# A change to a kernel

A Trainium2 kernel in Tile. Each change is traced through the code before it is run; then its result is given, and at the end why.

## The reference

~~~python
import numpy as np
import jax
import jax.numpy as jnp
def _softmax(x, axis=-1):
    return jax.nn.softmax(x, axis=axis)
def _gelu(x):
    return jax.nn.gelu(x, approximate=True)
def _silu(x):
    return jax.nn.silu(x)
def _sigmoid(x):
    return jax.nn.sigmoid(x)
def _layernorm(x, axis=-1, eps=1e-05):
    m = jnp.mean(x, axis=axis, keepdims=True)
    v = jnp.var(x, axis=axis, keepdims=True)
    return (x - m) / jnp.sqrt(v + eps)
def _scatter_add(tgt, idx, src, axis=0):
    return tgt.at[idx].add(src)
def _segment_sum(src, seg, n):
    return jax.ops.segment_sum(src, seg, n)
kernel_name = 'mk_adaln_ffn_d1_seqx_r2_4aee00'
def setup_inputs(seed: int=0):
    np.random.seed(seed)
    _w = jnp.asarray
    def _rec_inputs():
        import jax
        import jax.numpy as jnp
        _rk = jax.random.key(seed)
        x = -0.000125 + 0.9999 * jax.random.normal(jax.random.fold_in(_rk, 1), (4, 1024, 1024), jnp.float32)
        _lenS = 1024 - jax.random.randint(jax.random.fold_in(_rk, 7), (4,), 0, max(1, 1024 // 4) + 1, jnp.int32)
        _lenS2 = 1024 - jax.random.randint(jax.random.fold_in(_rk, 8), (4,), 0, max(1, 1024 // 4) + 1, jnp.int32)
        fside_BxSxS_0 = -1.52775e-05 + 0.999936 * jax.random.normal(jax.random.fold_in(_rk, 11), (4, 1024, 1024), jnp.float32)
        cond_512 = -5.03954e-05 + 1.00559 * jax.random.normal(jax.random.fold_in(_rk, 12), (4, 256), jnp.float32)
        return (x, fside_BxSxS_0, cond_512)
    x, fside_BxSxS_0, cond_512 = _rec_inputs()
    def _L0_cond_setup():
        import jax, jax.numpy as jnp
        from jax import lax
        import numpy as np
        B, T, C, TD = (8, 1024, 1024, 256)
        def _bi_wkv(r, k, v, w, u, time_emb):
            tf = jax.nn.sigmoid(jnp.sum(time_emb, axis=-1))[:, None, None]
            decay = jnp.exp(-jnp.exp(w.astype(jnp.float32)))[None, :] * (0.5 + 0.5 * tf[:, :, 0])
            kf = k.astype(jnp.float32)
            vf = v.astype(jnp.float32)
            ek = jnp.exp(jnp.minimum(kf, 30.0))
            ekv = ek * vf
            def step(carry, x):
                a, b = carry
                ekv_t, ek_t = x
                a = a * decay + ekv_t
                b = b * decay + ek_t
                return ((a, b), (a, b))
            ekv_t = jnp.swapaxes(ekv, 0, 1)
            ek_t = jnp.swapaxes(ek, 0, 1)
            init = (jnp.zeros_like(decay), jnp.zeros_like(decay))
            _, (nf, df) = lax.scan(step, init, (ekv_t, ek_t))
            _, (nb, db) = lax.scan(step, init, (ekv_t, ek_t), reverse=True)
            nf = jnp.swapaxes(nf, 0, 1)
            df = jnp.swapaxes(df, 0, 1)
            nb = jnp.swapaxes(nb, 0, 1)
            db = jnp.swapaxes(db, 0, 1)
            euk = jnp.exp(jnp.minimum(u.astype(jnp.float32)[None, None, :] + kf, 30.0))
            num = nf + nb - ekv + euk * vf
            den = df + db - ek + euk
            base = jax.nn.sigmoid(r.astype(jnp.float32)) * (num / jnp.maximum(den, 1e-08))
            out = base * (0.8 + 0.2 * tf)
            return out.astype(r.dtype)
        key = jax.random.key(seed)
        ks = jax.random.split(key, 6)
        return {'r': jax.random.normal(ks[0], (B, T, C), dtype=jnp.float32), 'k': jax.random.normal(ks[1], (B, T, C), dtype=jnp.float32), 'v': jax.random.normal(ks[2], (B, T, C), dtype=jnp.float32), 'w': jax.random.normal(ks[3], (C,), dtype=jnp.float32), 'u': jax.random.normal(ks[4], (C,), dtype=jnp.float32), 'time_emb': jax.random.normal(ks[5], (B, TD), dtype=jnp.float32)}
    _L0_cond_all = _L0_cond_setup()
    _L0_cond_in = {k: v for k, v in _L0_cond_all.items() if k in ('w', 'u')}
    del _L0_cond_all
    def _L0_ffn_setup():
        import jax, jax.numpy as jnp
        import numpy as np
        B, L, D = (4, 2048, 1024)
        DF = 4 * D
        CAPACITY_RATIO = 0.5
        key = jax.random.key(seed)
        ks = jax.random.split(key, 4)
        s = 0.02
        return {'x': jax.random.normal(ks[0], (B, L, D), dtype=jnp.float32), 'w_r': jax.random.normal(ks[1], (D,), dtype=jnp.float32) * s, 'b_r': jnp.zeros((), dtype=jnp.float32), 'w1': jax.random.normal(ks[2], (D, DF), dtype=jnp.float32) * s, 'b1': jnp.zeros((DF,), dtype=jnp.float32), 'w2': jax.random.normal(ks[3], (DF, D), dtype=jnp.float32) * s, 'b2': jnp.zeros((D,), dtype=jnp.float32)}
    _L0_ffn_all = _L0_ffn_setup()
    _L0_ffn_in = {k: v for k, v in _L0_ffn_all.items() if k in ('w_r', 'b_r', 'w1', 'b1', 'w2', 'b2')}
    del _L0_ffn_all
    return {'x': x, 'fside_BxSxS_0': fside_BxSxS_0, 'cond_512': cond_512, 'L0_cond_w': _L0_cond_in['w'], 'L0_cond_u': _L0_cond_in['u'], 'L0_ffn_w_r': _L0_ffn_in['w_r'], 'L0_ffn_b_r': _L0_ffn_in['b_r'], 'L0_ffn_w1': _L0_ffn_in['w1'], 'L0_ffn_b1': _L0_ffn_in['b1'], 'L0_ffn_w2': _L0_ffn_in['w2'], 'L0_ffn_b2': _L0_ffn_in['b2']}
def reference(x, fside_BxSxS_0, cond_512, L0_cond_w, L0_cond_u, L0_ffn_w_r, L0_ffn_b_r, L0_ffn_w1, L0_ffn_b1, L0_ffn_w2, L0_ffn_b2):
    import jax
    import jax.numpy as jnp
    def _L0_cond_ref(r, k, v, w, u, time_emb):
        import jax, jax.numpy as jnp
        from jax import lax
        import numpy as np
        B, T, C, TD = (8, 1024, 1024, 256)
        def _bi_wkv(r, k, v, w, u, time_emb):
            tf = jax.nn.sigmoid(jnp.sum(time_emb, axis=-1))[:, None, None]
            decay = jnp.exp(-jnp.exp(w.astype(jnp.float32)))[None, :] * (0.5 + 0.5 * tf[:, :, 0])
            kf = k.astype(jnp.float32)
            vf = v.astype(jnp.float32)
            ek = jnp.exp(jnp.minimum(kf, 30.0))
            ekv = ek * vf
            def step(carry, x):
                a, b = carry
                ekv_t, ek_t = x
                a = a * decay + ekv_t
                b = b * decay + ek_t
                return ((a, b), (a, b))
            ekv_t = jnp.swapaxes(ekv, 0, 1)
            ek_t = jnp.swapaxes(ek, 0, 1)
            init = (jnp.zeros_like(decay), jnp.zeros_like(decay))
            _, (nf, df) = lax.scan(step, init, (ekv_t, ek_t))
            _, (nb, db) = lax.scan(step, init, (ekv_t, ek_t), reverse=True)
            nf = jnp.swapaxes(nf, 0, 1)
            df = jnp.swapaxes(df, 0, 1)
            nb = jnp.swapaxes(nb, 0, 1)
            db = jnp.swapaxes(db, 0, 1)
            euk = jnp.exp(jnp.minimum(u.astype(jnp.float32)[None, None, :] + kf, 30.0))
            num = nf + nb - ekv + euk * vf
            den = df + db - ek + euk
            base = jax.nn.sigmoid(r.astype(jnp.float32)) * (num / jnp.maximum(den, 1e-08))
            out = base * (0.8 + 0.2 * tf)
            return out.astype(r.dtype)
        return _bi_wkv(r, k, v, w, u, time_emb)
    def _L0_ffn_ref(x, w_r, b_r, w1, b1, w2, b2):
        import jax, jax.numpy as jnp
        import numpy as np
        B, L, D = (4, 2048, 1024)
        DF = 4 * D
        CAPACITY_RATIO = 0.5
        b, l, d = x.shape
        k = int(l * CAPACITY_RATIO)
        scores = jnp.einsum('bld,d->bl', x, w_r) + b_r
        _, idx = jax.lax.top_k(scores, k)
        x_sel = jnp.take_along_axis(x, idx[:, :, None], axis=1)
        h = jax.nn.gelu(jnp.einsum('bkd,df->bkf', x_sel, w1) + b1)
        out_sel = jnp.einsum('bkf,fd->bkd', h, w2) + b2
        batch_ix = jnp.arange(b)[:, None]
        out = jnp.zeros_like(x).at[batch_ix, idx].set(out_sel)
        return out
    x = x + _L0_ffn_ref(_L0_cond_ref(x, fside_BxSxS_0, fside_BxSxS_0, L0_cond_w, L0_cond_u, cond_512), L0_ffn_w_r, L0_ffn_b_r, L0_ffn_w1, L0_ffn_b1, L0_ffn_w2, L0_ffn_b2)
    return x
_drawn_inputs = setup_inputs
def setup_inputs(seed=0):
    import zlib
    import numpy as np
    out = dict(_drawn_inputs(seed))
    spreads = {'L0_ffn_b1': (0.0, 0.1), 'L0_ffn_b2': (0.0, 0.1)}
    factors = {}
    for name, (base, spread) in spreads.items():
        noise = np.random.default_rng([zlib.crc32(name.encode()), seed]).standard_normal(out[name].shape)
        drawn = base * np.exp(spread * noise) if base else spread * noise
        out[name] = jnp.asarray(drawn.astype(out[name].dtype))
    for name, factor in factors.items():
        out[name] = (out[name] * factor).astype(out[name].dtype)
    return out
~~~

## The kernel

This version passes the check below. Parts that the changes do not touch are left out, as marked.

~~~python
from contextlib import ExitStack
from itertools import chain
import numpy as np
import concourse.bass as bass
import concourse.tile as tile
from concourse import bass_isa, mybir
from concourse.masks import make_identity
from concourse._compat import with_exitstack
F32 = mybir.dt.float32
F16 = mybir.dt.float16
BF16 = mybir.dt.bfloat16
I32 = mybir.dt.int32
AF = mybir.ActivationFunctionType
ALU = mybir.AluOpType
AX = mybir.AxisListType
PSUM = bass.MemoryType.PSUM
DRAM = bass.MemoryType.DRAM
B, T, C, F, TD = 4, 1024, 1024, 4096, 256
K = T // 2
P = 128
NT = T // P
NC = C // P
NF = F // P
NS = K // P
G = 2
FG = NF // G
FAST, FAST1 = 2, 3
SEVEN = (1, 2, 6, 7, 5, 4, 3)
NP = FG // 2
E30 = float(np.exp(np.float32(30.0)))
@with_exitstack
def adaln_ffn(ctx, tc, x, f, cond, cw, cu, w_r, b_r, w1, b1, w2, b2, out):
    nc = tc.nc
    V, A, PE, PL, SP = nc.vector, nc.scalar, nc.tensor, nc.gpsimd, nc.sync
    const = ctx.enter_context(tc.tile_pool(name="const", bufs=1))
    sm = ctx.enter_context(tc.tile_pool(name="sm", bufs=2))
    dram = ctx.enter_context(tc.tile_pool(name="dram", bufs=1, space=DRAM))
    wpool = ctx.enter_context(tc.tile_pool(name="wpool", bufs=4))
    early = ExitStack()
    rawp = early.enter_context(tc.tile_pool(name="rawp", bufs=3, side="right"))
    first = ExitStack()
    pp1 = first.enter_context(tc.tile_pool(name="pp1", bufs=1))
    pp2 = first.enter_context(tc.tile_pool(name="pp2", bufs=2))
    pq = first.enter_context(tc.tile_pool(name="pq", bufs=1, space=PSUM))
    x_rows = x.rearrange("b t c -> (b t) c")
    out_rows = out.rearrange("b t c -> (b t) c")
    yscr = [dram.tile([T, C], F32, name=f"yscr{b}") for b in range(B)]
    w1s = [dram.tile([P, 4096], F16, name=f"w1s{i}") for i in range(16)]
    w2s = [dram.tile([P, 4096], F16, name=f"w2s{i}") for i in range(16)]
    w1t = [dram.tile([P, 4096], F16, name=f"w1t{i}") for i in range(16)]
    w2t = [dram.tile([P, 4096], F16, name=f"w2t{i}") for i in range(16)]
    ident = const.tile([P, P], F32, name="ident")
    make_identity(nc, ident)
    ones = const.tile([P, P], F32, name="ones")
    PL.memset(ones, 1.0)
    iota = const.tile([P, K], F16, name="iota")
    PL.iota(iota, pattern=[[1, K]], base=0, channel_multiplier=0, allow_small_or_imprecise_dtypes=True)
    tok = const.tile([P, NT], F16, name="tok")
    PL.iota(tok, pattern=[[P, NT]], base=0, channel_multiplier=1, allow_small_or_imprecise_dtypes=True)
    after = const.tile([P, T], mybir.dt.int8, name="after")
# ... lines 61 to 64 left out
    behind = const.tile([P, NT], F32, name="behind")
    PL.iota(behind, pattern=[[-P, NT]], base=T - 1, channel_multiplier=-1, allow_small_or_imprecise_dtypes=True)
    one = const.tile([P, 1], F16, name="one")
    PL.memset(one, 1.0)
    ngd = const.tile([P, 2], F32, name="ngd")
    PL.memset(ngd[:, 0:1], -1e-8)
    PL.memset(ngd[:, 1:2], 1e-8)
    junk_a = const.tile([P, T], BF16, name="junk_a")
    junk_v = const.tile([P, K], BF16, name="junk_v")
    cols = const.tile([P, NF + 2 * NC], F32, name="cols")
# ... lines 75 to 77 left out
    small = pp1.tile([NF + 2 * NC, P], F32, name="small")
    cnd = pp1.tile([P, B * TD // P], F32, name="cnd")
    own = const.tile([P, B], F32, name="own")
    wr_b = const.tile([P, C], F32, name="wr_b")
    b2_b = const.tile([P, C], F32, name="b2_b")
    br_b = const.tile([P, 1], F32, name="br_b")
    def small_inputs():
        A.dma_start(out=small[0:NF, :], in_=b1.rearrange("(a p) -> a p", p=P))
        A.dma_start(out=small[NF : NF + NC, :], in_=cw.rearrange("(a p) -> a p", p=P))
        A.dma_start(out=small[NF + NC : NF + 2 * NC, :], in_=cu.rearrange("(a p) -> a p", p=P))
        A.dma_start(out=cnd, in_=cond.rearrange("b (q t) -> (b q) t", t=B * TD // P))
        PL.affine_select(own, ones[:, 0:B], pattern=[[-P // B, B]], compare_op=ALU.is_ge, fill=0.0, base=0, channel_multiplier=1)
        PL.affine_select(own, own, pattern=[[P // B, B]], compare_op=ALU.is_gt, fill=0.0, base=P // B, channel_multiplier=-1)
    def wide_inputs():
        SP.dma_start(out=wr_b, in_=w_r.rearrange("(o c) -> o c", o=1).to_broadcast([P, C]))
        SP.dma_start(out=br_b, in_=b_r.rearrange("(o c) -> o c", o=1).to_broadcast([P, 1]))
    def step(gen):
        return next(gen, "end") if gen is not None else "end"
    def pow2_scale(dst, src, name, room=0):
        t = sm.tile([P, 1], I32, name=f"pw_t{name}", tag="pw_t")
        e = sm.tile([P, 2], I32, name=f"pw_e{name}", tag="pw_e")
        V.tensor_scalar(t, src.bitcast(I32), 23, None, ALU.logical_shift_right)
        V.tensor_scalar(t, t, 1, None, ALU.add)
        V.tensor_scalar(t, t, 1, None, ALU.logical_shift_right)
        V.tensor_scalar(e[:, 0:1], t, -1, 205 - room, ALU.mult, ALU.add)
        V.tensor_scalar(e[:, 1:2], t, 49 + room, None, ALU.add)
        V.tensor_scalar(dst.bitcast(I32), e, 23, None, ALU.logical_shift_left)
    def sum_all(dst, src):
        r = sm.tile([P, 1], F32, name="sa_r")
        V.tensor_reduce(r, src, AX.X, ALU.add)
        ps = pm.tile([P, 1], F32, name="sa_ps", tag="pm")
        PE.matmul(ps, ones, r, start=True, stop=True)
        V.tensor_copy(dst, ps)
    dec = const.tile([P, B, NC], F32, name="dec")
    gain = const.tile([P, B, NC], F32, name="gain")
    start = const.tile([P, B, NC], F32, name="start")
    ngc = const.tile([P, B], F32, name="ngc")
    b1n = const.tile([P, 1], F32, name="b1n")
    sums = []
    def first_sums():
        r = sm.tile([P, 2], F32, name="sa_r2", bufs=1)
        for i, (_, src) in enumerate(sums):
            V.tensor_reduce(r[:, i : i + 1], src, AX.X, ALU.add)
        yield
        ps = pq.tile([P, 2], F32, name="sa_ps2", tag="kps0")
        PE.matmul(ps, ones, r, start=True, stop=True)
        for i, (dst, _) in enumerate(sums):
            V.tensor_copy(dst, ps[:, i : i + 1])
    def decays():
        psm = pq.tile([P, NF + 2 * NC], F32, name="psm", tag="num")
        PE.transpose(psm, small, ident[0 : NF + 2 * NC, 0 : NF + 2 * NC])
        V.tensor_copy(cols, psm)
        part = const.tile([P, 1], F32, name="part")
        V.tensor_reduce(part, cnd, AX.X, ALU.add)
        V.tensor_scalar(own, own, part, None, ALU.mult)
        dw = const.tile([P, NC], F32, name="dw")
# ... lines 134 to 136 left out
        csum = pq.tile([P, B], F32, name="csum", tag="den", bufs=2)
        PE.matmul(csum, ones, own, start=True, stop=True)
        tf = const.tile([P, B], F32, name="tf")
        A.activation(tf, csum, AF.Tanh, scale=0.5)
        dsc = const.tile([P, B], F32, name="dsc")
# ... lines 142 to 148 left out
        b1s = sm.tile([P, 1], F32, name="b1s", bufs=1)
# ... lines 150 to 152 left out
    def gains():
        d, c = dec.rearrange("p b n -> p (b n)"), gain.rearrange("p b n -> p (b n)")
        dn = sm.tile([P, B * NC], F32, name="dn", bufs=1)
        V.tensor_scalar(dn, d, 1.0, -1.0, ALU.subtract, ALU.mult)
        V.scalar_tensor_tensor(c, d, 1.0, dn, ALU.add, ALU.mult)
        V.tensor_scalar(c, c, 2.0**-40, None, ALU.max)
        V.reciprocal(dn, c)
        V.tensor_tensor(start.rearrange("p b n -> p (b n)"), d, dn, ALU.mult)
    w1r = w1.rearrange("(kc p) (i c) -> i p kc c", p=P, c=2 * P)
    w2r = w2.rearrange("(i a p) (h c) -> h i p a c", p=P, a=4, h=2)
    frob = [[const.tile([P, 1], F32, name=f"frob{k}{g}") for g in range(G)] for k in range(2)]
    wsc = [[const.tile([P, 2], F32, name=f"wsc{k}{g}") for g in range(G)] for k in range(2)]
    NCH = 16 // G
    def wload(k, i, name, q=SP, pool=None):
        raw = (pool or rawp).tile([P, 2048], F32, name=f"{name}{k}_{i}", tag="big" if pool else "raw")
        if k == 0:
            q.dma_start(out=raw.rearrange("p (a c) -> p a c", a=8), in_=w1r[i])
        else:
            q.dma_start(out=raw.rearrange("p (a c) -> p a c", a=4), in_=w2r[i % 2, i // 2])
        return raw
    def weight_stats(k, g):
        st = const.tile([P, NCH], F32, name=f"st{k}{g}")
# ... lines 175 to 187 left out
    def pin(ins):
        tc.keep_in_program_order(ins)
    state = [dict() for _ in range(B)]
    def cond_tile(b, ct):
        st = state[b]
        if ct == 0:
            st["scp"] = sm.tile([P, NT, NC], F32, name="scp")
            st["sqp"] = sm.tile([P, NC], F32, name="sqp")
# ... lines 196 to 199 left out
        def load():
            v["fk"] = cp2.tile([P, NT, P], F32, name="fk", tag="fk")
            SP.dma_start(out=v["fk"], in_=f[b].rearrange("(n p) c -> p n c", p=P)[:, :, cs])
            v["xs"] = cp2.tile([P, NT, P], F32, name="xs", bufs=3)
            SP.dma_start(out=v["xs"], in_=x[b].rearrange("(n p) c -> p n c", p=P)[:, :, cs])
        def s0():
            v["kps"] = kps = pc.tile([P, T], F32, name="kps", tag="pc")
            for n in range(NT):
                PE.transpose(kps[:, n * P : (n + 1) * P], v["fk"][:, n, :], ident)
        def exps():
            v["ek"] = cp1.tile([P, T], F32, name="ek")
            v["eu"] = cp1.tile([P, T], F32, name="eu")
            pin(A.activation(v["ek"], v["kps"], AF.Exp))
            pin(A.activation(v["eu"], v["kps"], AF.Exp, bias=uc[:, ct : ct + 1]))
        def s1():
            V.tensor_scalar(v["ek"], v["ek"], E30, gain[:, b, ct : ct + 1], ALU.min, ALU.mult)
            v["ekv"] = cp1.tile([P, T], F32, name="ekv")
            V.tensor_tensor(v["ekv"], v["ek"], v["kps"], ALU.mult)
            v["euv"] = cp1.tile([P, T], F32, name="euv")
            V.scalar_tensor_tensor(v["euv"], v["eu"], E30, v["kps"], ALU.min, ALU.mult)
            SP.dma_start(out=out[b].rearrange("(n p) c -> p n c", p=P)[:, :, cs], in_=v["xs"])
        def fore(to, src):
            v[to] = z = cp1.tile([P, T], F32, name=to)
            V.tensor_tensor_scan(z, db_, v[src], 0.0, ALU.mult, ALU.add)
            v["z" + to] = z0 = sm.tile([P, 1], F32, name="z0", bufs=4)
            V.tensor_scalar(z0, z[:, T - 1 : T], start[:, b, ct : ct + 1], None, ALU.mult)
        def back(to):
            z = v[to]
            V.tensor_tensor_scan(z[:, ::-1], db_, z[:, ::-1], v["z" + to], ALU.mult, ALU.add)
        def s2():
            fore("df", "ek")
            fore("nf", "ekv")
        def s3():
            back("nf")
        def s4():
            back("df")
            df = v["df"]
            V.scalar_tensor_tensor(df, v["eu"], E30, df, ALU.min, ALU.add)
        def relu():
            v["r0"] = r0 = cp1.tile([P, T], F32, name="r0")
            pin(A.activation(r0, v["df"], AF.Relu, bias=ngd[:, 0:1]))
        def ln():
            pin(A.activation(v["r0"], v["r0"], AF.Ln, bias=ngd[:, 1:2]))
        def recip():
            r0 = v["r0"]
            pin(A.activation(r0, r0, AF.Exp, scale=-1.0))
        def s4b():
            V.tensor_tensor(v["nf"], v["nf"], v["euv"], ALU.add)
        def s5():
            df, nf, r0 = v["df"], v["nf"], v["r0"]
            V.scalar_tensor_tensor(df, df, 1e-8, r0, ALU.max, ALU.mult)
            V.scalar_tensor_tensor(nf, nf, ngc[:, b : b + 1], r0, ALU.mult, ALU.mult)
            V.scalar_tensor_tensor(nf, df, 2.0, nf, ALU.subtract, ALU.mult)
        def s6():
            v["qps"] = qps = pc.tile([P, NT, P], F32, name="qps", tag="pc")
            for n in range(NT):
                PE.transpose(qps[:, n, :], v["nf"][:, n * P : (n + 1) * P], ident)
            v["y"] = cp1.tile([P, NT, P], F32, name="y")
            A.activation(v["y"], v["xs"], AF.Tanh, scale=0.5)
        def s7():
            y = v["y"]
            V.scalar_tensor_tensor(y, y, 1.0, v["qps"], ALU.add, ALU.mult)
            for n in range(NT):
                V.scalar_tensor_tensor(
                    junk_v[:, n % 4 * P : n % 4 * P + P], y[:, n, :], 1.0, wr_b[:, cs], ALU.mult, ALU.mult,
                    accum_out=st["scp"][:, n, ct : ct + 1],
                )
            A.activation(junk_a[:, 0:T], y.rearrange("p n c -> p (n c)"), AF.Square, accum_out=st["sqp"][:, ct : ct + 1])
        def s8():
            SP.dma_start(out=yscr[b].rearrange("(n p) c -> p n c", p=P)[:, :, cs], in_=v["y"])
        v.update(load=load, s0=s0, exps=exps, s1=s1, s2=s2, s3=s3, s4=s4, relu=relu, ln=ln, recip=recip, s4b=s4b, s5=s5, s6=s6, s7=s7, s8=s8)
        return v
    def cond_steps(b):
        tiles = [cond_tile(b, ct) for ct in range(NC)]
        def exps(t, nxt_):
            if nxt_:
                nxt_["s0"]()
            if t:
                t["relu"]()
# ... lines 279 to 317 left out
    def first_tile(ct):
# ... lines 319 to 324 left out
        def load():
            v["fk"] = pp2.tile([P, NT, P], F32, name="fk0")
            (A if ct == 1 else SP).dma_start(out=v["fk"], in_=f[b].rearrange("(n p) c -> p n c", p=P)[:, :, cs])
        def loadx():
            v["xs"] = pp2.tile([P, NT, P], F32, name="xs0", bufs=3)
            (A if ct < 2 else SP).dma_start(out=v["xs"], in_=x[b].rearrange("(n p) c -> p n c", p=P)[:, :, cs])
        def s0():
            v["kps"] = kps = pq.tile([P, T], F32, name="kps0")
            for n in range(NT):
                PE.transpose(kps[:, n * P : (n + 1) * P], v["fk"][:, n, :], ident)
            v["ek"] = pp2.tile([P, T], F32, name="ek0")
            A.activation(v["ek"], kps, AF.Exp)
            if ct == 0:
                V.tensor_scalar(v["ek"], v["ek"], E30, None, ALU.min)
        def s0b():
            v["eu"] = pp2.tile([P, T], F32, name="eu0")
            A.activation(v["eu"], v["kps"], AF.Exp, bias=uc[:, ct : ct + 1])
            v["y"] = pp2.tile([P, NT, P], F32, name="y0", bufs=4)
            A.activation(v["y"], v["xs"], AF.Tanh, scale=0.5)
            if ct > 1:
                PL.tensor_scalar(v["ek"], v["ek"], E30, None, ALU.min)
                PL.tensor_scalar(v["eu"], v["eu"], E30, None, ALU.min)
        def scan2(fw, bw, src):
            v[fw] = pp2.tile([P, T], F32, name=fw + "0")
            V.tensor_tensor_scan(v[fw], db_, v[src], 0.0, ALU.mult, ALU.add)
            v[bw] = pp2.tile([P, T + 1], F32, name=bw + "0")
            V.memset(v[bw][:, T : T + 1], 0.0)
            V.tensor_tensor_scan(v[bw][:, 0:T][:, ::-1], db_, v[src][:, ::-1], 0.0, ALU.mult, ALU.add)
        def sums(name, fw, bw, last):
            v[name] = ps = pq.tile([P, NT, P], F32, name=name, bufs=2 if name == "den" else 1)
            for n in range(NT):
                sl = slice(n * P, (n + 1) * P)
                PE.matmul(ps[:, n, :], v[fw][:, sl], ident, start=True, stop=False)
                PE.matmul(ps[:, n, :], v[bw][:, n * P + 1 : (n + 1) * P + 1], v["dg"], start=False, stop=False)
                PE.matmul(ps[:, n, :], v[last][:, sl], ident, start=False, stop=True)
        def s1():
            v["ekv"] = pp1.tile([P, T], F32, name="ekv0")
            if ct == 1:
                V.tensor_scalar(v["ek"], v["ek"], E30, None, ALU.min)
            V.tensor_tensor(v["ekv"], v["ek"], v["kps"], ALU.mult)
            if ct < 2:
                V.tensor_scalar(v["eu"], v["eu"], E30, None, ALU.min)
            v["euv"] = pp2.tile([P, T], F32, name="euv0")
            V.tensor_tensor(v["euv"], v["eu"], v["kps"], ALU.mult)
            SP.dma_start(out=out[b].rearrange("(n p) c -> p n c", p=P)[:, :, cs], in_=v["xs"])
        def s2():
            v["dg"] = dg = pp2.tile([P, P], F32, name="dg0")
            V.tensor_scalar(dg, ident, d, None, ALU.mult)
            scan2("df", "bb", "ek")
            scan2("nf", "nb", "ekv")
            sums("den", "df", "bb", "eu")
        def s2b():
            sums("num", "nf", "nb", "euv")
        def s3():
            v["r0"] = r0 = pp1.tile([P, NT, P], F32, name="r00")
            A.preload_act_table_set("natural_log_exp_and_others")
            A.activation(r0, v["den"], AF.Relu, bias=ngd[:, 0:1])
            A.activation(r0, r0, AF.Ln, bias=ngd[:, 1:2])
            A.activation(r0, r0, AF.Exp, scale=-1.0)
        def s4():
            r0 = v["r0"]
            v["e"] = e = pp1.tile([P, NT, P], F32, name="e0")
            V.scalar_tensor_tensor(e, v["den"], 1e-8, r0, ALU.max, ALU.mult)
        def s4b():
            r0, y, e = v["r0"], v["y"], v["e"]
            V.scalar_tensor_tensor(r0, v["num"], ngc[:, b : b + 1], r0, ALU.mult, ALU.mult)
            V.scalar_tensor_tensor(e, e, 2.0, r0, ALU.subtract, ALU.mult)
            V.scalar_tensor_tensor(y, y, 1.0, e, ALU.add, ALU.mult)
            SP.dma_start(out=yscr[b].rearrange("(n p) c -> p n c", p=P)[:, :, cs], in_=y)
        def s5():
            y = v["y"]
            for n in range(NT):
                V.scalar_tensor_tensor(
                    junk_v[:, n % 4 * P : n % 4 * P + P], y[:, n, :], 1.0, wr_b[:, cs], ALU.mult, ALU.mult,
                    accum_out=st["scp"][:, n, ct : ct + 1],
                )
            A.activation(junk_a[:, 0:T], y.rearrange("p n c -> p (n c)"), AF.Square, accum_out=st["sqp"][:, ct : ct + 1])
        v.update(load=load, loadx=loadx, s0=s0, s0b=s0b, s1=s1, s2=s2, s2b=s2b, s3=s3, s4=s4, s4b=s4b, s5=s5)
        return v
    def first_cond(extra, later):
        st = state[0]
        st["scp"] = sm.tile([P, NT, NC], F32, name="scp")
        st["sqp"] = sm.tile([P, NC], F32, name="sqp")
# ... lines 408 to 414 left out
        step(later)
        tiles[0]["s0"]()
        step(later)
        tiles[0]["s0b"]()
        wide_inputs()
        for i in range(NC):
# ... lines 421 to 428 left out
            if i + 1 < NC:
                tiles[i + 1]["s0"]()
                tiles[i + 1]["s0b"]()
            if i:
# ... lines 433 to 457 left out
    def topk_steps(b):
        st = state[b]
        sc = sm.tile([P, NT], F32, name="sc")
        V.tensor_reduce(sc, st["scp"], AX.X, ALU.add)
        V.tensor_scalar(sc, sc, br_b, None, ALU.add)
        m = sm.tile([P, 1], F32, name="m")
        V.tensor_reduce(m, st["sqp"], AX.X, ALU.add)
        st["ma"] = ma = sm.tile([P, 1], F32, name="ma")
        PL.partition_all_reduce(ma, m, P, bass_isa.ReduceOp.max)
        sps = pc.tile([P, T], F32, name="sps", tag="pc")
        for n in range(NT):
            PE.transpose(sps[:, n * P : (n + 1) * P], sc[:, n : n + 1].to_broadcast([P, P]), ident)
        st["ysc"] = ysc = sm.tile([P, 2], F32, name="ysc")
        pow2_scale(ysc, ma, f"y{b}", room=2 if b >= FAST1 else 0)
        if b >= FAST1:
            bts = xp.tile([P, 4, T], F16, name="bts", tag="big")
            ysels = xp.tile([P, 2, C], F32, name="ysels", tag="big")
        yield
        rk = pm.tile([P, NT], F32, name="rk", tag="pm")
        won = sm.tile([P, NT], F32, name="won")
        for n in range(NT):
            lo = n * P
            bt = cp2.tile([P, T], F16, name="bt", bufs=3) if b < FAST1 else bts[:, n % 4, :]
# ... lines 481 to 492 left out
        rank = sm.tile([P, NT], F32, name="rank")
        V.tensor_tensor(rank, rk, won, ALU.add)
        ips = pm.tile([P, NS], F32, name="ips", tag="pm")
        for n in range(NT):
            if n % 2 == 0:
                hots = cp2.tile([P, T], F16, name="hots", tag="bt", bufs=3) if b < FAST1 else bts[:, n // 2, :]
            hot = hots[:, n % 2 * K : n % 2 * K + K]
            V.tensor_scalar(hot, iota, rank[:, n : n + 1], None, ALU.is_equal)
            for s in range(NS):
                PE.matmul(
                    ips[:, s : s + 1], hot[:, s * P : (s + 1) * P], tok[:, n : n + 1],
                    start=(n == 0 and s == 0), stop=(n == NT - 1 and s == NS - 1),
                )
        st["idx"] = idx = sm.tile([P, NS], I32, name="idx")
        V.tensor_copy(idx, ips)
        st["idg"] = idg = sm.tile([P, NS], I32, name="idg", bufs=3)
        V.tensor_scalar(idg, ips, float(b * T), None, ALU.add)
        ysel = [None] * NS
        def gather(s):
            if b == 0:
                ysel[s] = ffn.tile([P, C], F32, name=f"ysel{s}", tag=f"xb{s}")
            else:
                ysel[s] = cp2.tile([P, C], F32, name=f"ysel{s}", tag="fk") if b < FAST1 else ysels[:, s % 2, :]
            PL.indirect_dma_start(
                out=ysel[s], out_offset=None, in_=yscr[b],
                in_offset=bass.IndirectOffsetOnAxis(ap=idx[:, s : s + 1], axis=0),
                bounds_check=T - 1, oob_is_err=False,
            )
        ahead = NS if b == 0 else 2
        for s in range(ahead):
            gather(s)
        yield
        yield
        st["xT"] = xT = ffn.tile([P, NC, 2, K], F16, name="xT")
        if b >= FAST1:
            x32 = [xp.tile([P, 4, K], F32, name=f"x32{h}", tag="big") for h in range(2)]
            st["xS"] = xS = xp.tile([P, NC, 2, K], F16, name="xS", bufs=1)
        for s in range(NS):
            for h in range(2):
                ps = pm.tile([P, 4, P], F32, name="xps", tag="pm")
# ... lines 533 to 538 left out
                V.scalar_tensor_tensor(lo, ps, st["ysc"][:, 0:1], hi, ALU.mult, ALU.subtract)
                if b >= FAST1:
                    A.activation(x32[h][:, :, s * P : (s + 1) * P], ps, AF.Copy)
            if s + ahead < NS:
                gather(s + ahead)
            yield
        if b >= FAST1:
            for h in range(2):
                a11, a21, a12, a22 = x32[h].rearrange("p (m a) (t c) -> a t p m c", a=2, t=2).rearrange("a t p m c -> (a t) p m c")
# ... lines 548 to 554 left out
    def base_load(b):
        st = state[b]
        st["xb"] = []
        for s in range(NS):
            t = ffn.tile([P, C], F32, name=f"xb{s}")
            PL.indirect_dma_start(
                out=t, out_offset=None, in_=x_rows,
                in_offset=bass.IndirectOffsetOnAxis(ap=st["idg"][:, s : s + 1], axis=0),
                bounds_check=B * T - 1, oob_is_err=False,
            )
            st["xb"].append(t)
    def base_bias(b, s):
        t = state[b]["xb"][s]
        V.tensor_tensor(t, t, b2_b, ALU.add)
    def h_scale(b, g):
        st = state[b]
        hb = sm.tile([P, 1], F32, name="hb")
        V.tensor_scalar(hb, st["ma"], frob[0][g], b1n, ALU.mult, ALU.add)
        V.tensor_scalar(hb, hb, 2.0, None, ALU.mult)
        hsc = sm.tile([P, 2], F32, name="hsc", bufs=3)
        pow2_scale(hsc, hb, f"h{b}{g}", room=2 if b >= FAST else 0)
        iv1 = sm.tile([P, 1], F32, name="iv1", bufs=3)
        V.tensor_tensor(iv1, st["ysc"][:, 1:2], wsc[0][g][:, 1:2], ALU.mult)
        st["hsc"], st["iv1"] = hsc, iv1
    order = []
    for b in range(B):
        for g in range(G):
            if b < FAST1:
                order += [(0, g * NCH + i) for i in range(NCH)]
            else:
                order += [(3, (g * NCH + i, t)) for i in range(0, NCH, 2) for t in range(4)]
            if b < FAST:
                order += [(1, (g * NCH // 2 + i) * 2 + h) for h in range(2) for i in range(NCH // 2)]
            else:
                order += [(2, (g, p, q)) for p in SEVEN for q in range(2)]
    NO = 2 * 16
    wt_of = {}
    def fetch(n, q=SP):
# ... lines 593 to 598 left out
        wt = wpool.tile([P, 2, 2048], F16, name=f"w{n}", tag="w")
# ... lines 600 to 630 left out
    def convert(n, part):
        if n >= NO or (n, part) in converted:
            return
        converted.add((n, part))
        k, i = order[n]
        if part == 0:
            wt_of[n][1] = wpool.tile([P, 2, 2048], F16, name=f"w{k}_{i}", tag="w")
        raw, wt = wt_of[n]
        split(k, wt, raw, wsc[k][i // NCH][:, 0:1], part)
    def right_sums(b11, b12, b21, b22):
        for out, x, y in ((b11, b12, b11), (b12, b22, b12), (b22, b22, b11), (b21, b21, b22)):
            V.tensor_tensor(out, x, y, ALU.subtract)
            yield
    def left_sums(s1, s2, s3, s4, a11, a12, a21, a22):
        for out, x, y, op in (
            (s1, a21, a22, ALU.add), (s3, a11, a21, ALU.subtract), (s2, s1, a11, ALU.subtract), (s4, a12, s2, ALU.subtract),
        ):
            V.tensor_tensor(out, x, y, op)
    def combine1_steps(tiles, stage=None):
        for i in tiles:
            raw = wload(0, i, "rawt", pool=stage)
            yield
            q = raw.rearrange("p (m q c) -> q p m c", m=4, q=4)
            yield from right_sums(*q)
            wt = stage.tile([P, 2, 2048], F16, name=f"vt{i}", tag="big") if stage else wpool.tile([P, 2, 2048], F16, name=f"vt{i}", tag="w")
            for part in range(2):
                split(0, wt, raw, wsc[0][i // NCH][:, 0:1], part)
                yield
            SP.dma_start(out=w1t[i], in_=wt.rearrange("p a c -> p (a c)"))
    def combine_steps():
        for i in range(NCH):
            raws = [wload(1, 2 * i + h, "rawt") for h in range(2)]
            yield
            (b11, b21), (b12, b22) = [r.rearrange("p (m a c) -> a p m c", m=2, a=2) for r in raws]
            yield from right_sums(b11, b12, b21, b22)
            for h in range(2):
                wt = wpool.tile([P, 2, 2048], F16, name=f"wt{i}{h}", tag="w")
                for part in range(2):
                    split(1, wt, raws[h], wsc[1][2 * i // NCH][:, 0:1], part)
                    yield
                SP.dma_start(out=w2t[2 * i + h], in_=wt.rearrange("p a c -> p (a c)"))
    def store(n):
        if 0 <= n < NO:
            k, i = order[n]
            SP.dma_start(out=(w1s, w2s)[k][i], in_=wt_of[n][1].rearrange("p a c -> p (a c)"))
    def l1_slot(b, g, n, j, fl):
# ... lines 677 to 680 left out
        ps = pm.tile([P, K], F32, name="l1", tag="pm")
        parts = 2 if b == 0 and fc == 0 else 1
        for q in range(parts):
            qs = slice(q * K // parts, (q + 1) * K // parts)
            for kc in range(NC):
                hi, lo = wt[0][:, kc // 2, kc % 2, :], wt[1][:, kc // 2, kc % 2, :]
                PE.matmul(ps[:, qs], hi, xT[:, kc, 0, qs], start=(kc == 0), stop=False)
                PE.matmul(ps[:, qs], hi, xT[:, kc, 1, qs], start=False, stop=False)
                PE.matmul(ps[:, qs], lo, xT[:, kc, 0, qs], start=False, stop=(kc == NC - 1))
        k, odd = fl // 2, fl % 2
        if b < FAST:
            ht = ffn.tile([P, 2, K], F16, name=f"h{fl}")
            st["hs"].append(ht)
            h32 = h32p.tile([P, K], F32, name="h32")
        else:
            if not odd:
                st["h2"] = h32p.tile([P, 2, K], F32, name="h2", tag="h32")
            h2 = st["h2"]
            h32 = h2[:, odd, :]
        def act():
            A.activation(h32, ps, AF.Gelu_apprx_tanh, bias=b1c[:, fc : fc + 1], scale=iv1)
            if b < FAST:
                A.activation(ht[:, 0, :], h32, AF.Copy, scale=hsc[:, 0:1])
        def dve():
            V.scalar_tensor_tensor(ht[:, 1, :], h32, hsc[:, 0:1], ht[:, 0, :], ALU.mult, ALU.subtract)
        if b < FAST:
            return [("a", act), ("v", dve)]
        return [("a", act)] + ([("v", lambda: left_operands(b, k, h2, hsc))] if odd else [])
    def left_operands(b, k, h2, hsc):
        a11, a12, a21, a22 = h2[:, 0, 0:256], h2[:, 1, 0:256], h2[:, 0, 256:512], h2[:, 1, 256:512]
        sums = h32p.tile([P, 4, 256], F32, name="hsum", bufs=1)
        t0 = ffn.tile([P, 2, 2, 256], F16, name="t0", tag=f"h{k}")
        t1 = ffn.tile([P, 2, 2, 256], F16, name="t1", tag=f"h{NP + k}")
        t2 = hx.tile([P, 2, 2, 256], F16, name=f"t2{k}")
        t3 = hx.tile([P, 2, 1, 256], F16, name=f"t3{k}")
        for t, src in ((t0, h2[:, :, 0:256]), (t3, h2[:, 1:2, 256:512]), (t1, sums[:, 0:2, :]), (t2, sums[:, 2:4, :])):
            if t is t1:
                left_sums(*[sums[:, i, :] for i in range(4)], a11, a12, a21, a22)
            A.activation(t[:, 0], src, AF.Copy, scale=hsc[:, 0:1])
            V.scalar_tensor_tensor(t[:, 1], src, hsc[:, 0:1], t[:, 0], ALU.mult, ALU.subtract)
        state[b]["ops"].append({1: (t0, 0), 2: (t0, 1), 3: (t2, 1), 4: (t3, 0), 5: (t1, 0), 6: (t1, 1), 7: (t2, 0)})
    def couple_steps(b, g, i, n):
        st = state[b]
        xT, xS, hsc, iv1 = st["xT"], st["xS"], st["hsc"], st["iv1"]
        h2 = xp.tile([P, 2, 2, K], F32, name="h2c", tag="big")
        lo, hi = slice(0, 256), slice(256, 512)
        left = {1: (xT, 0, lo), 2: (xT, 1, lo), 4: (xT, 1, hi), 5: (xS, 1, hi), 6: (xS, 0, lo), 7: (xS, 0, hi), 3: (xS, 1, lo)}
        right = {1: (0, 0), 2: (0, 1), 6: (1, 1), 7: (1, 0), 5: (2, 0), 4: (2, 1), 3: (3, 0)}
        banks = {}
        def gelu(x, e, cs, src=None):
            fc = 2 * (i + x) + e
            dst = h2[:, x, e, cs]
            A.activation(dst, dst if src is None else src, AF.Gelu_apprx_tanh, bias=b1c[:, fc : fc + 1], scale=iv1)
        def after(p, x, acc):
            h = h2[:, x]
            if p in (1, 6, 7):
                A.activation(h[:, int(p == 7), lo if p == 1 else hi], acc, AF.Copy)
            elif p in (2, 5, 4):
                dst = h[:, int(p == 5), lo if p == 2 else hi]
                V.tensor_tensor(dst, acc, dst, ALU.add)
                if p == 5:
                    gelu(x, 1, hi)
                if p == 4:
                    gelu(x, 0, slice(0, 512))
            else:
                gelu(x, 1, lo, acc)
                left_operands(b, i % NCH + x, h, hsc)
        for p in SEVEN:
            src, par, cs = left[p]
            t, slot = right[p]
            bank = {1: 0, 6: 0, 5: 0, 3: 0, 2: 1, 7: 2, 4: 2}[p]
            wt = wt_of[n + t][1].rearrange("p a (x r) -> p (a x) r", x=2)
            again = p not in (1, 2, 7)
            for x in range(2):
                if not again:
                    banks[bank, x] = pm.tile([P, 512], F32, name=f"l1_{bank}", tag="pm")
                acc = banks[bank, x][:, 0:256]
                w = wt[:, 2 * slot + x].rearrange("p (l m c) -> l m p c", l=2, m=4)
                for m in range(4):
                    xm = src[:, 2 * m + par]
                    PE.matmul(acc, w[0, m], xm[:, 0, cs], start=not again and m == 0, stop=False, skip_group_check=again)
                    PE.matmul(acc, w[0, m], xm[:, 1, cs], start=False, stop=False, skip_group_check=again)
                    PE.matmul(acc, w[1, m], xm[:, 0, cs], start=False, stop=m == 3, skip_group_check=again)
                yield [("v", lambda p=p, x=x, acc=acc: after(p, x, acc))]
    def seven_steps(b, n):
        st = state[b]
        iv2 = st["iv2"]
        banks = {}
        lo, hi = slice(0, 512), slice(512, 1024)
        xb = st["xb"]
        def mm(p, q, tb, pairs):
            wt = wt_of[n[p, q]][1].rearrange("p i (l m c) -> p l i m c", l=2, m=2)
            chain_ = {1: 0, 6: 0, 5: 0, 3: 0, 2: 1, 7: 2, 4: 2}[p]
            if p in (1, 2, 7) and (chain_, tb) not in banks:
                banks[chain_, tb] = pm.tile([P, 512], F32, name=f"acc{chain_}", tag="pm")
            acc = banks[chain_, tb]
            for m in pairs:
                t, o = st["ops"][q * 4 + m][p]
                ss = slice(tb * P, (tb + 1) * P)
                first = p in (1, 2, 7) and q + m == 0
                last = q * 4 + m == NP - 1
                again = p not in (1, 2, 7)
                hi, lo = wt[:, 0, m // 2, m % 2, :], wt[:, 1, m // 2, m % 2, :]
                PE.matmul(acc, t[:, 0, o, ss], hi, start=first, stop=False, skip_group_check=again)
                PE.matmul(acc, t[:, 0, o, ss], lo, start=False, stop=False, skip_group_check=again)
                PE.matmul(acc, t[:, 1, o, ss], hi, start=False, stop=last, skip_group_check=again)
            return acc
        def read(acc, dsts):
            def go():
                for s, cs in dsts:
                    V.scalar_tensor_tensor(xb[s][:, cs], acc, iv2, xb[s][:, cs], ALU.mult, ALU.add)
            return go
        to = {1: (0, lo), 2: (0, lo), 6: (2, lo), 7: (2, hi), 5: (2, hi), 4: (2, lo), 3: (0, hi)}
        for p in SEVEN:
            for q in range(2):
                for tb in range(2):
                    acc = mm(p, q, tb, range(4))
                    s, cs = to[p]
                    yield [("f", read(acc, [(s + tb, cs)]))] if q else []
    def l2_slot(b, g, n, i, half, j):
        st = state[b]
        hs = st["hs"]
        wt = wt_of[n][1].rearrange("p l (a c) -> p l a c", a=4)
        last_i = i == NCH // 2 - 1
        for s in (2 * j, 2 * j + 1):
            if i == 0:
                st["acc"][s] = pm.tile([P, 512], F32, name="acc", tag="pm")
            acc = st["acc"][s]
            ss = slice(s * P, (s + 1) * P)
            for a in range(4):
                ht = hs[4 * i + a]
                PE.matmul(acc, ht[:, 0, ss], wt[:, 0, a, :], start=(i == 0 and a == 0), stop=False)
                PE.matmul(acc, ht[:, 0, ss], wt[:, 1, a, :], start=False, stop=False)
                PE.matmul(acc, ht[:, 1, ss], wt[:, 0, a, :], start=False, stop=(last_i and a == 3))
        if not last_i:
            return None
        iv2, hsl = st["iv2"], slice(half * 512, (half + 1) * 512)
        pairs = [(st["xb"][s], st["acc"][s]) for s in (2 * j, 2 * j + 1)]
        def fin():
            for xb, acc in pairs:
                V.scalar_tensor_tensor(xb[:, hsl], acc, iv2, xb[:, hsl], ALU.mult, ALU.add)
        return fin
    def scatter(b, s):
        st = state[b]
        ins = PL.indirect_dma_start(
            out=out_rows, out_offset=bass.IndirectOffsetOnAxis(ap=st["idg"][:, s : s + 1], axis=0),
            in_=st["xb"][s], in_offset=None, bounds_check=B * T - 1, oob_is_err=False,
        )
        for other in st["scat"]:
            tc.declare_no_dep(ins.ins, other.ins, reason="the ranks are a permutation: no two slots hold the same token")
        st["scat"].append(ins)
    stats = weight_stats(0, 0)
    with tc.manual_schedule():
        later = decays()
        first_cond(stats, later)
        first.close()
        pc = ctx.enter_context(tc.tile_pool(name="pc", bufs=1, space=PSUM))
        pm = ctx.enter_context(tc.tile_pool(name="pm", bufs=6, space=PSUM))
        ffn = ctx.enter_context(tc.tile_pool(name="ffn", bufs=1))
        h32p = ctx.enter_context(tc.tile_pool(name="h32p", bufs=2))
        conds = ExitStack()
        cp1 = conds.enter_context(tc.tile_pool(name="cp1", bufs=1))
        cp2 = conds.enter_context(tc.tile_pool(name="cp2", bufs=2))
        stats2 = weight_stats(1, 0)
        step(stats2)
        fetch(0)
        fetch(1)
        for n, _ in enumerate(topk_steps(0)):
            if n == 0:
                step(stats)
            if n == 3:
                h_scale(0, 0)
                for p in range(3):
                    convert(p // 2, p % 2)
                fetch(2, PL)
        stats = stats2
    tc.no_sync_barrier()
    gains()
    later = []
    n = -1
    prep = None
    xp = None
    def last_cond_done():
        nonlocal xp, prep
        conds.close()
        xp = ctx.enter_context(tc.tile_pool(name="xp", bufs=5, reuse_waits="tile"))
        return
        yield
    for b in range(B):
        st = state[b]
        st["acc"] = [None] * NS
        st["scat"] = []
        if b == FAST:
            early.close()
            hx = ctx.enter_context(tc.tile_pool(name="hx", bufs=1, side="right", reuse_waits="tile"))
        base_load(b)
        nxt = None
        if b + 1 < B:
            nxt = chain(cond_steps(b + 1), last_cond_done() if b + 2 == B else (), topk_steps(b + 1))
        if b == FAST - 1:
            prep = chain(combine_steps(), combine1_steps(range(NCH)))
        s = 0
        pace = {"l1": (6, 8, 5, 99)[b], "l2": 99, "l7": 3, "lc": 99}
        for g in range(G):
            st["hs"], st["ops"] = [], []
            seven = None
            if b < FAST1:
                work = [("l1", i, j, 0) for i in range(NCH) for j in range(2)]
            else:
                work = [("lc", i, j, 0) for i in range(0, NCH, 2) for j in range(14)]
            first2 = len(work)
            if b < FAST:
                work += [("l2", i, j, h) for h in range(2) for i in range(NCH // 2) for j in range(2)]
            else:
                work += [("l7", p, q, tb) for p in range(7) for q in range(2) for tb in range(2)]
            for w, (kind, i, j, half) in enumerate(work):
                head = {"l1": j == 0, "l2": j == 0, "l7": half == 0, "lc": j % 4 == 0}[kind]
                n += head
                if head:
                    fetch(n + 2)
                    if n + 3 >= NO and prep is None:
                        fetch(n + 3)
                if w == first2:
                    st["iv2"] = sm.tile([P, 1], F32, name="iv2")
                    V.tensor_tensor(st["iv2"], st["hsc"][:, 1:2], wsc[1][g][:, 1:2], ALU.mult)
                acts, dves = [q for q in later if q[0] == "a"], [q for q in later if q[0] == "v"]
                fins = [q for q in later if q[0] == "f"]
                later = []
                for q in acts + fins:
                    q[1]()
                if kind in ("l7", "lc"):
                    for q in dves:
                        q[1]()
                    dves = []
                if kind == "l1":
                    later += l1_slot(b, g, n, j, 2 * i + j)
                elif kind == "lc":
                    if j == 0:
                        couple = couple_steps(b, g, g * NCH + i, n)
                    later += next(couple)
                elif kind == "l2":
                    fin = l2_slot(b, g, n, i, half, j)
                    if fin:
                        later.append(("f", fin))
                else:
                    if w == first2:
                        seven = seven_steps(b, {(p, q): n + 2 * k + q for k, p in enumerate(SEVEN) for q in range(2)})
                    later += next(seven)
                if b == 0:
                    convert(n + 1, j)
                    if j == 1:
                        store(n)
                    if s in (15, 31):
                        stats = weight_stats(*((0, 1) if s == 15 else (1, 1)))
                        step(stats)
                    elif s % 3 != 2 or s in (29, 44):
                        step(stats)
                if nxt is not None and w % pace[kind] != 2:
                    step(nxt)
                for q in dves:
                    q[1]()
                for _ in range(2 if b == FAST - 1 else s % 2):
                    step(prep)
                if 4 <= s < 4 + NS:
                    base_bias(b, s - 4)
                if g == 0 and w == len(work) - 2:
                    h_scale(b, 1)
                if g == 1 and w == len(work) - 1 and b + 1 < B:
                    while step(nxt) != "end":
                        pass
                    while step(prep) != "end":
                        pass
                    if b + 2 == B:
                        prep = combine1_steps(range(NCH, 2 * NCH), xp)
                    h_scale(b + 1, 0)
                s += 1
        for q in later:
            q[1]()
        later = []
        for q in range(NS):
            scatter(b, (q + 2) % NS if b >= FAST else q)
_INS = [
    'x', 'fside_BxSxS_0', 'cond_512', 'L0_cond_w', 'L0_cond_u', 'L0_ffn_w_r', 'L0_ffn_b_r',
    'L0_ffn_w1', 'L0_ffn_b1', 'L0_ffn_w2', 'L0_ffn_b2',
]
_OUTS = [((4, 1024, 1024), 'float32')]
def kernel(**inputs):
    import numpy as _np
    import concourse.bacc as _bacc
    import concourse.tile as _tile
    from concourse import mybir as _mybir
    from concourse.bass_utils import run_bass_kernel_spmd as _run
    nc = _bacc.Bacc("TRN2", target_bir_lowering=False, num_devices=1)
    arrays, args = {}, []
    for name in _INS:
        a = _np.ascontiguousarray(inputs[name])
        if a.ndim == 0:
            a = a.reshape(1)
        arrays[f"in_{name}_dram"] = a
        args.append(nc.dram_tensor(f"in_{name}_dram", a.shape, _mybir.dt.from_np(a.dtype), kind="ExternalInput").ap())
    for i, (shape, dtype) in enumerate(_OUTS):
        dt = _mybir.dt.from_np(_np.dtype(dtype))
        args.append(nc.dram_tensor(f"out_{i}_dram", shape, dt, kind="ExternalOutput").ap())
    with _tile.TileContext(nc) as tc:
        adaln_ffn(tc, *args)
    r = _run(nc, [arrays], core_ids=[0])
    got = tuple(r.results[0][f"out_{i}_dram"] for i in range(len(_OUTS)))
    return got[0]
~~~

## The check

Each version is built for the chip and then run in the instruction-level simulator with its race detector on. The run must end, and the outputs must be finite and agree with the reference within bounds. A version can fail by a data race, a semaphore race, a deadlock, NaN or inf, wrong values, a read of memory that it has not written, or a refusal by the build. The simulator fills memory that was never written with NaN and refuses most reads of bytes that still belong to an earlier tile. Tile gives a tile its slot at its first write; tiles of one tag take their slots in the order in which the code first writes them, while other ready work may be reordered; a deadlock over slots is found when the kernel is built. The race detector takes semaphore waits and drains, with what follows from them, as order. Queue order serves between TensorE's matmuls and transposes, except in the row-tile case below; on another engine it does not order a compute instruction's write after an earlier compute instruction's read, whatever the distance. It also counts as data races, when nothing orders them, two engines on one PSUM bank and 32-partition quadrant, reads included; two matmuls from different row tiles of one tiling mode into one bank and quadrant; and two Pool instructions in which different Q7 cores both read or both write the same 16 partitions, the cores being counted from each operand's start partition. A wait on an engine's compute instruction covers its earlier compute instructions. Most reads of SBUF or PSUM bytes last written under another tensor's name are refused, padding included.

## Change 1, to the kernel above

~~~diff
--- before.py
+++ after.py
@@ -880,6 +880,7 @@
         if b == FAST - 1:
             prep = chain(combine_steps(), combine1_steps(range(NCH)))
         s = 0
+        s0 = 40 if b >= FAST1 else 6
         pace = {"l1": (6, 8, 5, 99)[b], "l2": 99, "l7": 3, "lc": 99}
         for g in range(G):
             st["hs"], st["ops"] = [], []
@@ -939,10 +940,10 @@
                     step(nxt)
                 for q in dves:
                     q[1]()
-                for _ in range(2 if b == FAST - 1 else s % 2):
+                for _ in range(2 if b == FAST - 1 else 2 * (kind == 'l7')):
                     step(prep)
-                if 4 <= s < 4 + NS:
-                    base_bias(b, s - 4)
+                if s0 <= s < s0 + NS:
+                    base_bias(b, s - s0)
                 if g == 0 and w == len(work) - 2:
                     h_scale(b, 1)
                 if g == 1 and w == len(work) - 1 and b + 1 < B:
~~~

### Trace

1. The hunks in order.
   - Hunk 1 adds a Python integer `s0`: 40 for b = 3, else 6.
   - Hunk 2a changes the number of `step(prep)` calls per slot. For b = 1 it stays 2. Otherwise `s % 2` becomes 2 in an `l7` slot and 0 elsewhere. It touches the issue of `rawt`/`vt` tiles (`xp`, tag `big`), the sums on Vector, and the DRAM stores into `w1t`.
   - Hunk 2b moves the four `base_bias` calls from s = 4..7 to `s0..s0+3`; it touches `xb0..xb3` and `b2_b`.

2. Does the name `s0` collide? `cond_tile` and `first_tile` each define their own local `def s0()`, so the outer integer never reaches them. Closed by those inner definitions.

3. Does every `base_bias` run once, on written data? For b = 0 and 1 there are 32 slots per g, 64 in all, so 6..9 falls inside. For b = 2 there are 16 + 28 = 44 per g. For b = 3 there are 56 + 28 = 84 per g, so 40..43 lies in g = 0's `lc` part. `base_load(b)` has gathered into `xb{s}` before the slots. `b2_b`'s writer is in left-out lines, but every read moves later only.

4. Could the bias clash with the accumulation? `fin` and `read` do `xb = acc * iv2 + xb`, which commutes with adding `b2_b`. For b = 3 the first `f` entry arises only in `l7`, at s >= 56, beyond 43. All of it is Vector work on tiles that Tile tracks. The scatter comes after the loop, so this move is sound.

5. Who is `prep` for each b? At b = 0 it is None, and `step(None)` returns "end". At b = 1 it is `combine_steps` then `combine1_steps(range(NCH))`, drained by `while step(prep) != "end"`. At b = 2 it is exhausted, so the extra calls do nothing. At the end of b = 2, `prep = combine1_steps(range(NCH, 2 * NCH), xp)` makes tiles i = 8..15, with no call yet made.

6. Calls per tile in `combine1_steps`: one yield after `wload`, four from `right_sums`, two after `split`, seven in all. `SP.dma_start(out=w1t[i], ...)` stands after the seventh yield, so it is issued on the next call. With m = i - 8, the store is in call 7m + 8. Tile 8: call 8. Tile 12: call 36. Tile 14: call 50. Tile 15: call 57.

7. Calls in b = 3, old rule: one on each odd s. Call 57 falls at s = 113. The pair (14, 15) is `lc` with i = 6 in g = 1, w = 42..55, s = 126..139, and its fetches start two heads earlier (w = 36, s = 120). Call 57 preceded them.

8. Calls in b = 3, new rule: s = 0..55 is `lc`, no call. s = 56..83 is `l7`, 28 slots by 2, so calls 1..56. s = 84..139 is `lc` in g = 1, no call. s = 140 makes calls 57 and 58. The drain loop needs `b + 1 < B`, false for b = 3, so it supplies none.

9. Do early tiles make it? Call 8 comes at s = 59 and call 15 at s = 63. The first g = 1 fetch is made from the `l7` heads near s = 80. Tiles 8 and 9 are stored by then, and tiles 10..14 are all stored by call 50, s = 80. These close.

10. Does tile 15? The order entries `(3, (14, t))`, t = 0..3, are fetched from `fetch(n + 2)` at s = 120, 124, 126, 130. The store into `w1t[15]` is issued at s = 140. The body of `fetch` is partly left out. The consumer is printed: `couple_steps` with i = 14 uses `x in range(2)` with `fc = 2 * (i + x) + e`, so x = 1 needs tile 15. Its seven products include right-hand operands that are sums, and `right_sums` results of W1 reach DRAM only through `w1t`. So the `fetch` of some t must read `w1t[15]`.

11. Could Tile delay the read until the later store? Dependencies follow traced accesses: the read is traced before the only write of `w1t[15]`, leaving at best a write-after-read edge. Nothing earlier wrote this tile, as b = 1's `combine1_steps` covers only 0..7. The read finds bytes nobody wrote.

12. Could slots of `big` block first? After `vt15` come four `h2c` tiles in g = 1 before its store, in five slots; `vt15` can keep its own. No cycle shows.

13. Weighing: the bias move is harmless. The step budget of 56 falls one call short of the 57 needed, so the last store trails its readers on every schedule. Forecast: a read of never-written `w1t[15]`; if it were let through, NaN would follow in the last products.

Verdict before the run: it reads memory that it has not written, or goes out of bounds (chance of passing: 4 in 100).

### Result

The version produced NaN or inf.

~~~text
NonfiniteError: w1t15_129 has 262144 nan elements, 100%
~~~

## Trying a fix

Steps 6, 8 and 10 found this fault: `w1t15_129` is the DRAM tile `w1t[15]`, whose store needs call 57 against 56 made. The 262144 NaN elements are 128 by 2048, likely one fetch's share. The repair must supply one more call before s = 120; the last `l7` slot stays nearest the change.

~~~diff
--- before.py
+++ after.py
@@ -941,5 +941,5 @@
                 for q in dves:
                     q[1]()
-                for _ in range(2 if b == FAST - 1 else 2 * (kind == 'l7')):
+                for _ in range(2 if b == FAST - 1 else 2 * (kind == 'l7') + (w == len(work) - 1)):
                     step(prep)
                 if s0 <= s < s0 + NS:
~~~

For b = 3 the slot s = 83 now makes calls 55, 56 and 57, so the store of `w1t[15]` precedes the fetches from s = 120 on. For b = 0 `prep` is None, and for b = 2 it is exhausted. `vt15` frees its `big` slot before the `h2c` tiles of g = 1, which lowers slot pressure. The left-out body of `fetch` remains a risk, as does a fault that the NaN hid, but neither seems likely. Chance of passing: 91 in 100.

The patched version passed the check.

The run confirms that one more call of `prep` by s = 83 suffices; the patched version was not run on a chip. It cures the fault. The change's `l7`-only pacing and the bias move stay, though neither hunk was tested alone. For b = 3, call 57 issues the last store and also ends the generator, so the added call in the last slot of g = 1 does nothing. A single `step(prep)` between the two groups should serve too; it was not run. The bound s = 120 is that of the earliest fetch of the pair (14, 15); which of its four fetches reads `w1t[15]` stands in left-out lines, so the true bound may be later. "one fetch's share" guesses at left-out lines of `fetch`.

## Why change 1 failed

The rule that decides the case, that the simulator fills memory that was never written with NaN, comes from the stated check. Tile orders accesses as traced, so a read traced before the only write does not wait for it. Before the change the `s % 2` spacing protected these lines, since it stepped `prep` through the `lc` slots as well. A chip would be harmed too (not run): by the code's order the weights would be whatever DRAM held.

The trace in hindsight. The forecast was right about the failure and its cause; the run reports it as NaN, where the verdict named a read of unwritten memory. Steps 6 to 10 decided it, and recounting gives the same figures. Step 10 rested on the left-out body of `fetch` and inferred the read from `couple_steps`; the message settles it by naming the tile. The simulator reported the NaN on that tile itself, ahead of the products that step 13 mentions. The slot doubt of step 12 stopped neither build. The patched version keeps the bias at s = 40..43 for b = 3 and passes, in line with steps 3 and 4.

To carry over. When a change alters how often a generator that fills scratch is stepped, count the calls up to the one that issues each tile's store, which may follow that tile's last yield, and compare that slot with the first fetch of the same tile. A drain loop helps only the fetches that come after it.
